# A change to a kernel

A Trainium2 kernel in raw Bass. Each change is traced through the code before it is run; then its result is given, and at the end why.

## The inputs

From the reference program:

~~~python
kernel_name = 'mk_seq_postln_d1_jaxref_r8_e10f01'
~~~

The reference program's inputs, by name, type and shape:

~~~text
L0_attn_x: float32 [8, 512, 128]
L0_attn_Wq: float32 [128, 128]
L0_attn_bq: float32 [128]
L0_attn_Wk: float32 [128, 128]
L0_attn_bk: float32 [128]
L0_attn_Wv: float32 [128, 128]
L0_attn_bv: float32 [128]
L0_attn_Wo: float32 [128, 128]
L0_attn_bo: float32 [128]
L0_attn_phase_modulators: float32 [16, 16]
L0_attn_interference_weights: float32 [16]
L0_ffn_index_b: int32 [256]
L0_ffn_index_t: int32 [256]
L0_ffn_sw1: float32 [64, 128]
L0_ffn_sb1: float32 [64]
L0_ffn_sw2: float32 [64, 128]
L0_ffn_sb2: float32 [64]
L0_ffn_sw3: float32 [128, 64]
L0_ffn_sb3: float32 [128]
L0_ffn_s_ln_g: float32 [64]
L0_ffn_s_ln_b: float32 [64]
L0_ffn_sg_w: float32 [1, 128]
L0_ffn_sg_b: float32 [1]
L0_ffn_eg_w: float32 [8, 128]
L0_ffn_eg_b: float32 [8]
L0_ffn_exp_bias: float32 [8]
L0_ffn_ew1: float32 [8, 64, 128]
L0_ffn_eb1: float32 [8, 64]
L0_ffn_ew2: float32 [8, 64, 128]
L0_ffn_eb2: float32 [8, 64]
L0_ffn_ew3: float32 [8, 128, 64]
L0_ffn_eb3: float32 [8, 128]
L0_ffn_sel_ln_g: float32 [64]
L0_ffn_sel_ln_b: float32 [64]
~~~

## The kernel

This version passes the check below. Parts that the changes do not touch are left out, as marked.

~~~python
from contextlib import ExitStack
import numpy as np
import concourse.bass as bass
from concourse import mybir
ALU = mybir.AluOpType
ACT = mybir.ActivationFunctionType
AX = mybir.AxisListType
F32 = mybir.dt.float32
F32R = mybir.dt.float32r
I32 = mybir.dt.int32
I16 = mybir.dt.int16
BF16 = mybir.dt.bfloat16
P = 128
B, S, E = 8, 512, 128
H, D = 16, 8
W = 16
HID = 64
EXPERTS = 8
M = 256
NB = 4
NG = B // NB
T = S // P
GT = NB * T
NT = B * T
UNITS = NG * H
L = 32
SCALE = float(1.0 / np.sqrt(D))
EPS = 1e-5
MAGIC = float(1.5 * 2 ** 23)
TWO_PI_PARTS = (6.28125, 0.0019350051879882812, 3.019916050561733e-07)
RSQRT_MAGIC = float(0x5f3759df)
NEWTON_STEPS = 3
SLOTS = 3
W_GROUPS = [(0, 3), (3, 3), (6, 3), (9, 3), (12, 3), (15, 1)]
DVE_KT = 2
X_BATCHES = 2
X_COLS = X_BATCHES * S
PIECES = DVE_KT * NB // X_BATCHES
LOG2_E = float(np.log2(np.e))
BIASED_MAGIC = float(1.5 * 2 ** 23 + 127)
LOWEST_Y = -126.0
EXP2 = (1.0000000005541674, 0.6931472057372656, 0.24022646890630472, 0.05550328776967869, 0.009618488957523083,
        0.00133999312182961, 0.00015345811891707452)
PIECE_LINKS = 3 + len(EXP2) - 1
FIRST_LINKS = 5
PIECE_STEPS = {2: (0, 0), 4: (0, 1), 7: (1, 0), 8: (1, 1), 10: (2, 0), 12: (2, 1), 13: (3, 0), 14: (3, 1)}
PRODUCT_STEPS = {5: 0, 9: 1, 13: 2, 15: 3}
NWG = len(W_GROUPS)
FIRST_OF = {w0: g for g, (w0, n) in enumerate(W_GROUPS)}
LAST_OF = {w0 + n - 1: g for g, (w0, n) in enumerate(W_GROUPS)}
SLOT_OF = {w: w - w0 for w0, n in W_GROUPS for w in range(w0, w0 + n)}
R_S = 3 * D
R_AUG = R_S + 2
HIGH_BITS = -4096
PREP_LINKS = 6
A = D + 1
VPAD = (SLOTS - 1) * A
LOOP_TILES, LOOP_CHUNKS = 2, GT // 2
TAIL_TILES, TAIL_CHUNKS = 4, GT // 4
HALF = TAIL_CHUNKS // 2
KERR = 2.7e-18 * 1e6
COS_ONE = 2.0 ** -12 / KERR * 0.99
B_LINKS = 5
E_LOADS = 16 * 11
ALL_STORED = 16 * (1 + LOOP_CHUNKS + 2)
MOE_DONE = 7
FF_STEPS = {12: 1, 13: 2, 15: 3, 16: 4, 19: 5, 28: 6, 30: 7}
FF_EXP_STEP = 18
def postln_kernel(nc, a):
    with ExitStack() as ctx:
        def sb(name, shape, dt=F32):
            return ctx.enter_context(nc.sbuf_tensor(name, shape, dt))
        def sem(name):
            return ctx.enter_context(nc.semaphore(name))
        x_group = sb("x_group", [P, NB * S])
        comb = sb("comb", [P, NT, E])
        s_t = sb("s_t", [P, 2, T * NB * S])
        x_rows = s_t[:, 1, 0:NT * E].rearrange("p (j e) -> p j e", e=E)
        probs = sb("probs", [P, 2, T * NB * S])
        weighted = sb("weighted", [P, W, GT * D])
        x_next = weighted[:].rearrange("p w n -> p (w n)")
        o_sb = sb("o_sb", [P, 2, S])
        q_t = sb("q_t", [P, S])
        k_t = sb("k_t", [P, S])
        v_t = sb("v_t", [P, S])
        q_s = sb("q_s", [P, S], F32R)
        k_s = sb("k_s", [P, S], F32R)
        low_rows = sb("low_rows", [P, 2, 2])
        m_pad = sb("m_pad", [P, T, P])
        v_pad = sb("v_pad", [P, 2, GT, A + 2 * VPAD])
        r_z = sb("r_z", [P, GT * SLOTS])
        x_y = sb("x_y", [P, X_COLS])
        x_p = sb("x_p", [P, X_COLS])
        x_2k = sb("x_2k", [P, X_COLS], BF16)
        c2_last = sb("c2_last", [P, H])
        high = x_y[:].rearrange("p (i s) -> p i s", i=2)
        ident = sb("ident", [P, P])
        w_qkv = sb("w_qkv", [P, 3, E])
        b_qkv = sb("b_qkv", [P, 3, H])
        w_head = sb("w_head", [P, 2, 3, L])
        b_head = sb("b_head", [P, 2, 3])
        c2 = sb("c2", [P, W, H])
        c2_head = sb("c2_head", [P, 2, W])
        iw = sb("iw", [P, W])
        half_pi = sb("half_pi", [P, 1])
        pm = probs[:, 1, 0:4 * W * H].rearrange("p (k n) -> p k n", k=4)
        w_o = sb("w_o", [P, E])
        sw12 = comb[:, NT - 1, :]
        sw12_t = sb("sw12_t", [P, 2 * HID])
        sw3 = comb[:, NT - 3:NT - 1, :].rearrange("p a (c h) -> p a c h", h=HID)
        sw3_t = sb("sw3_t", [P, 2, P])
        rows = sb("rows", [P, 5, E])
        BO, SB12, SB3, LN_S, LN_X = range(5)
        class Chunk:
            WIDTHS = (E, E, E, E, E, HID, HID, 6, 1, 1, 1, 1, 1)
            def __init__(self, k, buffers):
                self.k, self.buffers = k, buffers
                (self.xr, self.xb, self.tt, self.y, self.x1, self.u, self.e,
                 self.stats, self.mean, self.var, self.rstd, self.nt, self.shift) = buffers
                self.h, self.x1b = self.xr, self.y
            def part(self, t0, k):
                return Chunk(k, [b[:, t0:t0 + k, :] for b in self.buffers])
        def new_chunk(k, take):
            return Chunk(k, [take(k * n).rearrange("p (k n) -> p k n", k=k) for n in Chunk.WIDTHS])
        loop_memory = sb("loop_memory", [P, LOOP_TILES * sum(Chunk.WIDTHS)])
        loop_taken = [0]
        def from_loop_memory(n):
            loop_taken[0] += n
            return loop_memory[:, loop_taken[0] - n:loop_taken[0]]
        loop_chunk = new_chunk(LOOP_TILES, from_loop_memory)
        comb_chunk = loop_chunk.tt
        x_bo = x_group[:].rearrange("p (k e) -> p k e", e=E)
        flat_probs = probs[:].rearrange("p a n -> p (a n)")
        flat_s = s_t[:].rearrange("p a n -> p (a n)")
        taken = [0]
        def scratch(n):
            taken[0] += n
            return flat_s[:, taken[0] - n:taken[0]]
        MT = M // P
        EC = EXPERTS * HID // P
        tail_taken = [0]
        def from_tail_memory(n):
            if tail_taken[0] + n > 2 * T * NB * S:
                return scratch(n)
            tail_taken[0] += n
            return flat_probs[:, tail_taken[0] - n:tail_taken[0]]
        tail = new_chunk(GT + 2 * MT, from_tail_memory)
        rest, moe = tail.part(0, GT), tail.part(GT, 2 * MT)
        ew = scratch(3 * EC * P).rearrange("p (i c d) -> p i c d", i=3, c=EC)
        ew_t = scratch((3 * EC + 1) * P).rearrange("p (c d) -> p c d", d=P)
# ... lines 151 to 154 left out
        G = 1 + EXPERTS
# ... lines 156 to 180 left out
        psum = ctx.enter_context(nc.psum_tensor("psum", [P, 8, S], F32))
# ... lines 182 to 185 left out
        def products_of(wg):
            return psum[:, 7, :] if wg == NWG - 1 else o_ps[wg % 2]
        names = ("x_loaded x2_loaded sw3_zeroed w_loaded ffw_loaded pm_loaded xg_loaded masks_zeroed b_loaded masks_ready low_step xn_stored m_ready "
                 "i_loaded i_ready e_loaded e_zeroed ew_turned ew_ready gathered scattered m_pe m_dve m_act "
                 "x_squared b_step st_shared  r_ready r_max ones_ready w_summed bound_chain flag_ready "
                 "c_free c_staged c_proj c_qkv c_vturned c_v c_scores c_angle c_cos c_max c_exp c_sum c_turned "
                 "c_copied c_out c_tile c_chain "
                 "c2_step cos_done x_turned x_copied staged proj_done qkv_ready scores_done max_done mrow_done "
                 "qa_ready st_done st_copied exp_done pv_done o_copied ot_done rz_done norm_done comb_done prep_chain chain "
                 "ffw_turned ffw_ready xr_loaded xb_ready cs_ready x1_ready x1_stored y2_ready out_stored "
                 "ff_pe1 ff_pe2 ff_pe3 ff_pe4 ff_pe6 ff_pe7 ff_dve1 ff_dve3 ff_dve4 ff_dve5 ff_dve6 ff_exp "
                 "x1b_ready ln_ready x1_act tt_act piece_ready piece_used piece_chain u_act y2_act").split()
        s = {n: sem(n) for n in names}
        x_dram = a["L0_attn_x"].rearrange("b (t p) e -> p (b t) e", p=P)
        out_dram = a["out"].rearrange("b (t p) e -> p (b t) e", p=P)
        x1_dram = a["x1"].rearrange("(j p) e -> p j e", p=P)
        def on_all(ap, n):
            return ap.rearrange("(o n) -> o n", o=1).broadcast_to([P, n])
        def chunk_of(c):
            return tail.part(c * TAIL_TILES, TAIL_TILES), LOOP_CHUNKS + c, GT + c * TAIL_TILES
        def tail_bank(stage, c):
            return psum[:, {1: (0, 1, 2, 3), 2: (4, 5, 6, 7), 3: (0, 1, 2, 3), 4: (4, 5, 6, 7), 6: (0, 1, 2, 3), 7: (7, 0, 1, 2)}[stage][c], :]
        def one_way(eng):
            eng.wait_ge(s["flag_ready"], 1)
            return eng.value_load(flag[0:1, 0:1], min_val=0, max_val=1)
        class Linked:
            def __init__(self, dve, chain, base):
                self.dve, self.chain, self.base, self.n = dve, chain, base, 0
            def __call__(self, ins):
                self.n += 1
                ins.then_inc(self.chain, 1)
                self.dve.wait_ge(self.chain, self.base + self.n)
        C_WAVE = 12
        C_TILE = W * C_WAVE
        C_UNIT = T * C_TILE
# ... lines 221 to 254 left out
        def cos_act(act):
            with act.Fori(0, UNITS) as u:
                for qt in range(T):
                    with act.Fori(0, W) as w:
                        t1 = (u * T + qt) * W + w + 1
                        act.wait_ge(s["c_angle"], t1)
                        nc.scalar.activation(wave[2], wave[1], ACT.Sin, bias=half_pi[:, 0:1], scale=-1.0).then_inc(s["c_cos"], 1)
                        act.wait_ge(s["c_max"], t1)
                        for b in range(NB):
                            last = nc.scalar.activation(wave[3][:, b, :], wave[2][:, b, :], ACT.Exp, bias=cos_small[:, 0, b:b + 1],
                                                        accum_out=cos_small[:, 1, b:b + 1])
                        last.then_inc(s["c_exp"], 1)
# ... lines 267 to 319 left out
        def _(sp):
# ... lines 321 to 345 left out
            with sp.Fori(0, LOOP_CHUNKS) as k:
                tile = bass.ds(k * LOOP_TILES, LOOP_TILES)
                sp.dma_start(loop_chunk.xr, x_dram[:, tile, :]).then_inc(s["xr_loaded"], 16)
                sp.wait_ge(s["x1_ready"], k + 1)
                sp.dma_start(x1_dram[:, tile, :], loop_chunk.x1).then_inc(s["x1_stored"], 16)
                sp.wait_ge(s["y2_ready"], k + 2)
                sp.dma_start(out_dram[:, tile, :], loop_chunk.y).then_inc(s["out_stored"], 16)
            with sp.If(fast == 1):
                sp.wait_ge(s["proj_done"], UNITS + 1)
# ... lines 355 to 369 left out
            for ready, act_ready, dram, src, stored in (("x1_ready", "x1_act", x1_dram, rest.x1, "x1_stored"),
                                                        ("y2_ready", "y2_act", out_dram, rest.y, "out_stored")):
                n = HALF * TAIL_TILES
                sp.wait_ge(s[ready], LOOP_CHUNKS + HALF + (1 if ready == "y2_ready" else 0))
                sp.dma_start(dram[:, GT:GT + n, :], src[:, 0:n, :]).then_inc(s[stored], 16)
                sp.wait_ge(s[act_ready], TAIL_CHUNKS - HALF)
# ... lines 376 to 379 left out
        def _(pool):
# ... lines 381 to 385 left out
            def stage(n, p, done=s["staged"]):
                h = n % H
                for part in range(3):
                    m = 2 if part else 3
                    nc.gpsimd.tensor_copy(w_head[:, p, 0:m, part * D:(part + 1) * D], w_qkv[:, 0:m, bass.ds(h * D, D)])
                nc.gpsimd.tensor_copy(b_head[:, p, :], b_qkv[:, :, bass.ds(h, 1)])
                nc.gpsimd.tensor_copy(c2_head[:, p, :], c2[:, :, bass.ds(h, 1)]).then_inc(done, 1)
            def add_rows(ch, k, loaded):
                pool.wait_ge(s["xr_loaded"], loaded)
                nc.gpsimd.tensor_tensor(ch.xb, ch.xr, rows[:, BO:BO + 1, :].broadcast_to([P, ch.k, E]), ALU.add) \
                    .then_inc(s["xb_ready"], 1)
            def add_sb3(ch, k, ready=None):
                pool.wait_ge(*(ready or (s["x1_ready"], k + 1)))
                nc.gpsimd.tensor_tensor(ch.x1b, ch.x1, rows[:, SB3:SB3 + 1, :].broadcast_to([P, ch.k, E]), ALU.add) \
                    .then_inc(s["x1b_ready"], 1)
# ... lines 401 to 408 left out
            with pool.If(fast == 1):
                for g in range(NG):
# ... lines 411 to 413 left out
                    with pool.Fori(g * H // 2, (g + 1) * H // 2) as i:
                        for half in range(2):
                            pool.wait_ge(s["exp_done"], (i * 2 + half) * W + 1)
                            stage(i * 2 + half + 1, 1 - half)
                            if g == 1 and half == 0:
                                k = i - H // 2
                                pool.wait_ge(s["y2_ready"], k + 1)
                                nc.gpsimd.tensor_copy(comb_chunk, comb[:, bass.ds(k * LOOP_TILES, LOOP_TILES), :]) \
                                    .then_inc(s["cs_ready"], 1)
                                add_rows(loop_chunk, k, k * 16 + 16)
                                add_sb3(loop_chunk, k)
            with pool.Else():
                pool.wait_ge(s["st_copied"], T)
# ... lines 427 to 431 left out
                with pool.Fori(0, LOOP_CHUNKS) as k:
                    pool.wait_ge(s["c_free"], UNITS + 1)
                    pool.wait_ge(s["y2_ready"], k + 1)
                    nc.gpsimd.tensor_copy(comb_chunk, comb[:, bass.ds(k * LOOP_TILES, LOOP_TILES), :]) \
                        .then_inc(s["cs_ready"], 1)
                    add_rows(loop_chunk, k, k * 16 + 16)
                    add_sb3(loop_chunk, k)
            pool.wait_ge(s["xr_loaded"], 16 * (LOOP_CHUNKS + 1))
            nc.gpsimd.tensor_tensor(x_bo, x_bo, rows[:, BO:BO + 1, :].broadcast_to([P, GT, E]), ALU.add).then_inc(s["xb_ready"], 1)
# ... lines 441 to 445 left out
            for c in range(TAIL_CHUNKS):
                add_sb3(*chunk_of(c)[:2], (s["x1_act"], c - HALF + 1) if c >= HALF else None)
            pool.wait_ge(s["m_dve"], MOE_DONE)
            pool.wait_ge(s["out_stored"], ALL_STORED)
# ... lines 450 to 454 left out
        def _(act):
# ... lines 456 to 473 left out
            def exp_of_h(ch, k):
                act.wait_ge(s["ff_dve4"], k + 1)
                nc.scalar.activation(ch.e, ch.h[:, :, 0:HID], ACT.Exp, scale=-1.0).then_inc(s["ff_exp"], 1)
            fast = one_way(act)
            with act.If(fast == 1):
                for g in range(NG):
                    with act.Fori(g * H // 2, (g + 1) * H // 2) as i:
                        for p in range(2):
# ... lines 482 to 484 left out
                            for w in range(W):
                                if g == 1 and p * W + w == FF_EXP_STEP:
                                    exp_of_h(loop_chunk, i - H // 2)
                                act.wait_ge(s["pv_done"], u * W + (w + 1))
                                n0 = DVE_KT * NB * S if w == W - 1 else 0
                                nc.scalar.activation(probs[:, w % 2, n0:], s_t[:, p, n0:], ACT.Exp,
                                                     scale=c2_head[:, p, w:w + 1]).then_inc(s["exp_done"], 1)
            with act.Else():
                cos_act(act)
                with act.Fori(0, LOOP_CHUNKS) as k:
                    exp_of_h(loop_chunk, k)
            def copy_tile(stage, c, done, n=TAIL_TILES):
                ch, k, t0 = chunk_of(c)
                act.wait_ge(s[f"ff_pe{stage}"], k + 1)
                nc.scalar.activation(ch.tt[:, 0:n, :].rearrange("p k e -> p (k e)"), tail_bank(stage, c)[:, 0:n * E], ACT.Copy) \
                    .then_inc(s[done], 1)
            def scale_tiles(src, dst, chunks, done):
                for c in chunks:
                    for j in range(c * TAIL_TILES, (c + 1) * TAIL_TILES):
                        last = nc.scalar.activation(dst[:, j, :], src[:, j, :], ACT.Identity, bias=tail.shift[:, j, :],
                                                    scale=tail.rstd[:, j, :])
                    last.then_inc(s[done], 1)
# ... lines 507 to 520 left out
            act.wait_ge(s["m_dve"], 3)
            nc.scalar.activation(moe.e, moe.h[:, :, 0:HID], ACT.Exp, scale=-1.0).then_inc(s["m_act"], 1)
            act.wait_ge(s["m_dve"], 4)
            nc.scalar.activation(pair, pair, ACT.Exp).then_inc(s["m_act"], 1)
            act.wait_ge(s["ln_ready"], 2)
            scale_tiles(tail.u, tail.u, range(0, HALF), "u_act")
            for c in range(TAIL_CHUNKS):
                copy_tile(6, c, "ff_dve6", TAIL_TILES // 2)
            act.wait_ge(s["ln_ready"], 3)
            scale_tiles(tail.xb, tail.y, range(HALF, TAIL_CHUNKS), "y2_act")
        def in_parts(link, which, done):
            for i, src, dst in which:
                last = nc.vector.tensor_scalar(high[:, i, :].bitcast(I32), src[:].bitcast(I32), HIGH_BITS, None, ALU.bitwise_and)
            link(last)
            for i, src, dst in which:
                last = nc.vector.tensor_scalar(high[:, i, :], high[:, i, :], low_rows[:, i, 1:2], None, ALU.mult)
            link(last)
            for i, src, dst in which:
                last = nc.vector.scalar_tensor_tensor(out=dst[:], in0=src[:], scalar=low_rows[:, i, 0:1], in1=high[:, i, :],
                                                      op0=ALU.mult, op1=ALU.add)
            last.then_inc(done, 1)
        def piece_dve(dve, piece, half, u, p, h):
            n = u * PIECES + piece
            link = Linked(dve, s["piece_chain"], n * PIECE_LINKS + half * FIRST_LINKS)
            a = [c * (-1) ** i for i, c in enumerate(EXP2)]
            def horner(c):
                link(nc.vector.scalar_tensor_tensor(out=x_p[:], in0=x_p[:], scalar=c, in1=x_y[:], op0=ALU.add, op1=ALU.mult))
            if half == 0:
                scores = s_t[:, p, piece * X_COLS:(piece + 1) * X_COLS]
                link(nc.vector.tensor_scalar(x_y[:], scores, c2_last[:, bass.ds(h, 1)], LOWEST_Y, ALU.mult, ALU.max))
                dve.wait_ge(s["piece_used"], n + 1)
                link(nc.vector.tensor_scalar(x_p[:], x_y[:], BIASED_MAGIC, None, ALU.add))
                low_halves = x_p[:].bitcast(I16).rearrange("p (n o) -> p n o", o=2)[:, :, 0:1]
                nc.vector.tensor_scalar(x_2k[:].bitcast(I16).rearrange("p (n o) -> p n o", o=1), low_halves, 7, None,
                                        ALU.logical_shift_left)
                link(nc.vector.scalar_tensor_tensor(out=x_y[:], in0=x_p[:], scalar=BIASED_MAGIC, in1=x_y[:],
                                                    op0=ALU.subtract, op1=ALU.subtract))
                link(nc.vector.tensor_scalar(x_p[:], x_y[:], a[-1], None, ALU.mult))
                horner(a[-2])
            else:
                for c in a[-3:0:-1]:
                    horner(c)
                nc.vector.scalar_tensor_tensor(out=x_p[:], in0=x_p[:], scalar=a[0], in1=x_2k[:],
                                               op0=ALU.add, op1=ALU.mult).then_inc(s["piece_ready"], 1)
            assert link.n == (PIECE_LINKS - FIRST_LINKS if half else FIRST_LINKS), link.n
        def piece_pe(pe, piece, u, p):
            pe.wait_ge(s["piece_ready"], u * PIECES + (piece + 1))
            if piece == 0:
                pe.wait_ge(s["o_copied"], u * NWG + 2)
            kt, b0 = piece * X_BATCHES // NB, piece * X_BATCHES % NB
            for i in range(X_BATCHES):
                b = b0 + i
                last = nc.tensor.matmul(products_of(NWG - 1)[L * b:L * b + SLOTS * A, :], v_pad[:, p, b * T + kt, VPAD:VPAD + SLOTS * A],
                                        x_p[:, i * S:(i + 1) * S], start=(kt == 0), stop=False)
            last.then_inc(s["piece_used"], 1)
        def prep_pe(pe, step, n, p, group, first=False):
            def banks(j):
                return psum[:, 4:8, :] if first and j % 2 else prep
            if step == 1:
                pe.wait_ge(s["staged"], n + 1)
                if not first:
                    pe.wait_ge(s["st_copied"], n * T)
                if not first:
                    pe.wait_ge(s["xg_loaded"], group * 16 + 16)
                for i in range(3):
                    for b in range(NB):
# ... lines 587 to 589 left out
            if 2 <= step < 2 + T:
                qt = step - 2
                if qt == 0 or (first and qt == 1):
                    pe.wait_ge(s["qkv_ready"], n + 1)
                else:
                    pe.wait_ge(s["max_done"], n * T + (qt - 1 if first else qt))
                for b in range(NB):
                    last = nc.tensor.matmul(banks(qt)[:, b, :], q_s[L * b:L * b + R_S, qt * P:(qt + 1) * P],
# ... lines 598 to 606 left out
            if 4 + T <= step < 4 + 2 * T:
                kt = step - 4 - T
                if kt == 0 or (first and kt == 1):
                    pe.wait_ge(s["qa_ready"], n + 1)
                elif first:
                    pe.wait_ge(s["st_shared" if kt % 2 else "st_copied"], kt // 2)
                else:
                    pe.wait_ge(s["st_copied"], n * T + kt)
                for b in range(NB):
                    last = nc.tensor.matmul(banks(kt)[:, b, :], k_s[L * b:L * b + R_AUG, kt * P:(kt + 1) * P],
                                            q_s[L * b:L * b + R_AUG, :], start=True, stop=True)
                last.then_inc(s["st_done"], 1)
        def prep_dve(dve, step, n, p, first=False):
            def banks(j):
                return psum[:, 4:8, :] if first and j % 2 else prep
            if step == 1:
                dve.wait_ge(s["proj_done"], n + 1)
                link = Linked(dve, s["prep_chain"], n * PREP_LINKS)
                nc.vector.tensor_scalar(v_t[:], prep[:, 2, :], b_head[:, p, 2:3], None, ALU.add)
                nc.vector.tensor_scalar(q_t[:], prep[:, 0, :], b_head[:, p, 0:1], SCALE, ALU.add, ALU.mult)
                link(nc.vector.tensor_scalar(k_t[:], prep[:, 1, :], b_head[:, p, 1:2], None, ALU.add))
                in_parts(link, ((0, q_t, q_s), (1, k_t, k_s)), s["qkv_ready"])
            if 2 <= step < 2 + T:
                qt = step - 2
                dve.wait_ge(s["scores_done"], n * T + (qt + 1))
                nc.vector.tensor_reduce(m_pad[:, qt, :].rearrange("p (b l) -> p b l", l=L)[:, :, R_S:R_S + 1],
                                        banks(qt), AX.X, ALU.max, negate=True).then_inc(s["max_done"], 1)
                if qt == T - 1:
                    dve.wait_ge(s["max_done"], n * T + T)
                    cols = m_pad[:].rearrange("p t (b l) -> p t b l", l=L)
                    nc.vector.tensor_copy(cols[:, :, :, R_S + 1], cols[:, :, :, R_S]).then_inc(s["m_ready"], 1)
            if step == 2 + T:
                dve.wait_ge(s["mrow_done"], n + 1)
                nc.vector.tensor_copy(v_pad[:, p, :, VPAD:VPAD + A].rearrange("p (b t) e -> p t b e", b=NB),
                                      prep[:, 1, :].rearrange("p (t b l) -> p t b l", t=T, b=NB)[:, :, :, 0:A])
                link = Linked(dve, s["prep_chain"], n * PREP_LINKS + PREP_LINKS // 2)
                link(nc.vector.tensor_tensor(q_t[:], prep[:, 0, :], q_t[:], ALU.add))
                in_parts(link, ((0, q_t, q_s),), s["qa_ready"])
            if 4 + T <= step < 4 + 2 * T:
                kt = step - 4 - T
                if not (first and kt % 2):
                    dve.wait_ge(s["st_done"], n * T + (kt + 1))
                    nc.vector.tensor_copy(s_t[:, p, kt * NB * S:(kt + 1) * NB * S],
                                          banks(kt).rearrange("p b q -> p (b q)")) \
                        .then_inc(s["st_copied"], 1 + T // 2 if first and kt == T - 2 else 1)
        def tile_of(bank, j, n=E):
            return bank[:, j * E:j * E + n]
        def ff_pe(pe, stage, ch, k, bank, source=None, ready=None):
            if stage == 1:
                for j in range(ch.k):
                    last = nc.tensor.transpose(tile_of(bank, j), source[:, j, :], ident[:])
                last.then_inc(s["ff_pe1"], 1)
            if stage == 2:
                pe.wait_ge(s["ff_dve1"], k + 1)
                for j in range(ch.k):
                    last = nc.tensor.matmul(tile_of(bank, j), ch.tt[:, j, :], w_o[:], start=True, stop=True)
                last.then_inc(s["ff_pe2"], 1)
            if stage == 3:
                pe.wait_ge(*(ready or (s["x1_ready"], k + 1)))
                for j in range(ch.k):
# ... lines 667 to 684 left out
        def silu_times(link, ch):
            nc.vector.tensor_tensor(ch.u, ch.h[:, :, 0:HID], ch.h[:, :, HID:E], ALU.mult)
            link(nc.vector.tensor_scalar(ch.e, ch.e, 1.0, None, ALU.add))
            link(nc.vector.reciprocal(ch.e, ch.e))
            link(nc.vector.tensor_tensor(ch.u, ch.u, ch.e, ALU.mult))
        def tile_stats(ch, src):
            for j in range(ch.k):
                last = nc.vector.bn_stats(ch.stats[:, j, :], src[:, j, :])
            return last
        def rstd_of(link, ch, n):
            var, y, t = ch.var, ch.rstd, ch.nt
            mean_e, sq_e, mean_o, sq_o = (ch.stats[:, :, i:i + 1] for i in (1, 2, 4, 5))
            nc.vector.tensor_tensor(ch.mean, mean_e, mean_o, ALU.add)
            nc.vector.tensor_tensor(t, mean_e, mean_o, ALU.subtract)
            link(nc.vector.tensor_tensor(var, sq_e, sq_o, ALU.add))
            nc.vector.tensor_scalar(ch.mean, ch.mean, 0.5, None, ALU.mult)
            nc.vector.tensor_scalar(var, var, 1.0 / n, EPS, ALU.mult, ALU.add)
            link(nc.vector.scalar_tensor_tensor(out=y, in0=t, scalar=0.25, in1=t, op0=ALU.mult, op1=ALU.mult))
            link(nc.vector.tensor_tensor(var, var, y, ALU.add))
            link(nc.vector.tensor_scalar(t.bitcast(I32), var.bitcast(I32), 1, None, ALU.logical_shift_right))
            link(nc.vector.tensor_scalar(y.bitcast(I32), t.bitcast(I32), -1.0, RSQRT_MAGIC, ALU.mult, ALU.add))
            for _ in range(NEWTON_STEPS):
                link(nc.vector.scalar_tensor_tensor(out=t, in0=y, scalar=-0.5, in1=y, op0=ALU.mult, op1=ALU.mult))
                link(nc.vector.tensor_tensor(t, t, var, ALU.mult))
                link(nc.vector.scalar_tensor_tensor(out=y, in0=t, scalar=1.5, in1=y, op0=ALU.add, op1=ALU.mult))
        def scaled(ch, src, dst):
            for j in range(ch.k):
                last = nc.vector.tensor_scalar(dst[:, j, :], src[:, j, :], ch.mean[:, j, :], ch.rstd[:, j, :],
                                               ALU.subtract, ALU.mult)
            return last
        def normalised(link, ch, src, n, dst, done=None):
            link(tile_stats(ch, src))
            rstd_of(link, ch, n)
            last = scaled(ch, src, dst)
            if done is not None:
                last.then_inc(done, 1)
            else:
                link(last)
        def ff_dve(dve, stage, ch, k, bank, link):
# ... lines 724 to 758 left out
        CHUNK_LINKS = 2 * LINKS_2 + LINKS_5
        STAGES = (1, 2, 3, 4, 5, 6, 7)
        def experts_weights_pe(pe):
            pe.wait_ge(s["e_loaded"], E_LOADS)
            for i in range(3):
                for c in range(EC):
                    nc.tensor.transpose(tile_of(psum[:, i, :], c), ew[:, i, c, :], ident[:])
            nc.tensor.transpose(psum[:, 3, 0:G], gate_rows[0:G, :], ident[0:G, 0:G]).then_inc(s["ew_turned"], 1)
# ... lines 767 to 783 left out
        def experts_turn_pe(pe):
            pe.wait_ge(s["m_dve"], 5)
            nc.tensor.transpose(tile_of(psum[:, 6, :], 0), moe.u[:, 0:MT, :].rearrange("p a h -> p (a h)"), ident[:])
            for j in range(MT):
                for c in range(EC):
                    nc.tensor.transpose(tile_of(psum[:, 4 + j, :], c), zx[:, j, c, :], ident[:])
                last = nc.tensor.transpose(tile_of(psum[:, 6, :], 1 + j), zx[:, j, EC, :], ident[:])
            last.then_inc(s["m_pe"], 1)
        def experts_down_pe(pe):
            pe.wait_ge(s["m_dve"], 6)
            for j in range(MT):
                nc.tensor.matmul(tile_of(psum[:, 3, :], j), moe.tt[:, 0, :], sw3_t[:, j, :], start=True, stop=True)
            for j in range(MT):
                for c in range(EC + 1):
                    last = nc.tensor.matmul(tile_of(psum[:, 3, :], MT + j), zx_t[:, j, c, :], ew_t[:, 2 * EC + c, :],
                                            start=(c == 0), stop=(c == EC))
            last.then_inc(s["m_pe"], 1)
        def wide(ap, n):
            return ap.broadcast_to([P, MT, n])
        def two(bank):
            return bank[:, 0:MT * E].rearrange("p (j e) -> p j e", e=E)
        mask = chosen.rearrange("p j (e o) -> p j e o", o=1).broadcast_to([P, MT, EXPERTS, HID])
        def experts_hidden_dve(dve, link):
            def by_expert(ap):
                return ap.rearrange("p j (e h) -> p j e h", h=HID)
# ... lines 809 to 857 left out
        def experts_sum_dve(dve, link):
            dve.wait_ge(s["m_pe"], 5)
            link(nc.vector.tensor_tensor(moe.xb[:, 0:MT, :], two(psum[:, 3, :]), wide(rows[:, SB3:SB3 + 1, :], E), ALU.add))
            for j in range(MT):
                last = nc.vector.scalar_tensor_tensor(out=moe.xb[:, j, :], in0=moe.xb[:, j, :], scalar=pair[:, j, 0:1],
                                                      in1=moe.x1[:, j, :], op0=ALU.mult, op1=ALU.add)
            link(last)
            for j in range(MT):
                last = nc.vector.scalar_tensor_tensor(out=moe.xb[:, j, :], in0=tile_of(psum[:, 3, :], MT + j), scalar=pair[:, j, 1:2],
                                                      in1=moe.xb[:, j, :], op0=ALU.mult, op1=ALU.add)
            link(last)
        def tail_dve(dve):
            link = Linked(dve, s["chain"], LOOP_CHUNKS * CHUNK_LINKS)
            chunks = [chunk_of(c)[:2] for c in range(TAIL_CHUNKS)]
            def src(stage, c):
                return tail_bank(stage, c).rearrange("p (k e) -> p k e", e=E)
            def shifts(ch):
                nc.vector.scalar_tensor_tensor(out=ch.shift, in0=ch.mean, scalar=-1.0, in1=ch.rstd,
                                               op0=ALU.mult, op1=ALU.mult).then_inc(s["ln_ready"], 1)
# ... lines 877 to 908 left out
            for at, op, done in ((0, ALU.mult, None), (HID, ALU.add, s["ff_dve5"])):
                last = nc.vector.tensor_tensor(expert.u, expert.u, wide(rows[:, LN_X:LN_X + 1, at:at + HID], HID), op)
                last = nc.vector.tensor_tensor(shared.u, shared.u, rows[:, LN_S:LN_S + 1, at:at + HID].broadcast_to([P, GT + MT, HID]), op)
                if done is None:
                    link(last)
                else:
                    last.then_inc(done, TAIL_CHUNKS)
                    dve.wait_ge(done, LOOP_CHUNKS + TAIL_CHUNKS)
# ... lines 917 to 921 left out
            experts_sum_dve(dve, link)
            done = tail.part(0, GT + MT)
            link(tile_stats(done, done.xb))
            rstd_of(link, done, E)
            shifts(done)
            for ch, k in chunks[:HALF]:
                scaled(ch, ch.xb, ch.y).then_inc(s["y2_ready"], 1)
            experts = tail.part(GT, MT)
            scaled(experts, experts.xb, experts.y).then_inc(s["m_dve"], 1)
        @block.tensor
        def _(pe):
            def turn_x(g):
                pe.wait_ge(s["x_loaded" if g == 0 else "x2_loaded"], 16)
                for q in range(4):
                    n = g * 4 + q
                    if q >= 2:
                        pe.wait_ge(s["x_copied"], n - 1)
                    for j in range(4):
                        last = nc.tensor.transpose(psum[:, 4 + q % 2, j * P:(j + 1) * P], x_rows[:, n * 4 + j, :], ident[:])
                    last.then_inc(s["x_turned"], 1)
# ... lines 942 to 957 left out
            with pe.If(fast == 1):
                for g in range(NG):
                    with pe.Fori(g * H // 2, (g + 1) * H // 2) as i:
                        for p in range(2):
                            u = i * 2 + p
                            def turn_products(wg):
                                n1 = u * NWG + (wg + 1)
                                pe.wait_ge(s["o_copied"], n1 + 2)
                                pe.wait_ge(s["norm_done"], n1)
                                for qt in range(T):
                                    last = nc.tensor.transpose(psum[:, 6, qt * P:(qt + 1) * P],
                                                               o_sb[:, wg % 2, qt * P:(qt + 1) * P], ident[:])
                                last.then_inc(s["ot_done"], 1)
                            for w in range(W):
                                if w in PRODUCT_STEPS:
                                    piece_pe(pe, PRODUCT_STEPS[w], u, p)
                                pe.wait_ge(s["exp_done"], u * W + (w + 1))
                                if w in FIRST_OF:
                                    wg = FIRST_OF[w]
                                    pe.wait_ge(s["o_copied"], u * NWG + (wg + 1))
                                c0 = VPAD - A * SLOT_OF[w]
                                for kt in range(DVE_KT if w == W - 1 else 0, T):
                                    for b in range(NB):
                                        at = (kt * NB + b) * S
# ... lines 982 to 985 left out
                                last.then_inc(s["pv_done"], 1)
                                prep_pe(pe, w, u + 1, 1 - p, 1 if g == 1 else (i * 2 + p + 1) // H)
                                if g == 1 and p * W + w in FF_STEPS:
                                    stage = FF_STEPS[p * W + w]
                                    if stage == 1:
                                        pe.wait_ge(s["cs_ready"], i - H // 2 + 1)
                                    if stage in (1, 6):
                                        pe.wait_ge(s["st_copied"], (u + 1) * T + T)
                                    ff_pe(pe, stage, loop_chunk, i - H // 2, ff_bank, comb_chunk)
                                if w in FIRST_OF and w > 0:
                                    turn_products(wg - 1)
                            turn_products(NWG - 1)
            with pe.Else():
                cos_pe(pe)
                with pe.Fori(0, LOOP_CHUNKS) as k:
                    pe.wait_ge(s["cs_ready"], k + 1)
                    for stage in STAGES:
                        ff_pe(pe, stage, loop_chunk, k, ff_bank, comb_chunk)
            pe.wait_ge(s["comb_done"], UNITS)
            pe.wait_ge(s["y2_ready"], LOOP_CHUNKS + 1)
            for stage in (1, 2, 3, 4, 6, 7):
# ... lines 1007 to 1014 left out
                for c in range(TAIL_CHUNKS):
                    ch, k, t0 = chunk_of(c)
                    ready = {3: (s["x1_act"], c - HALF + 1), 4: (s["tt_act"], c - HALF + 1)}[stage] if stage in (3, 4) and c >= HALF else None
                    ff_pe(pe, stage, ch, k, tail_bank(stage, c), comb[:, t0:t0 + ch.k, :], ready)
            experts_down_pe(pe)
        @block.vector
        def _(dve):
# ... lines 1022 to 1030 left out
            dve.wait_ge(s["c2_step"], 2)
            for i, part in enumerate(TWO_PI_PARTS):
                nc.vector.scalar_tensor_tensor(out=pm[:, 0, :], in0=pm[:, 1, :], scalar=-part, in1=pm[:, 0, :],
                                               op0=ALU.mult, op1=ALU.add).then_inc(s["c2_step"], 1)
                dve.wait_ge(s["c2_step"], 3 + i)
# ... lines 1036 to 1039 left out
            def copy_x(g):
                for q in range(4):
                    dve.wait_ge(s["x_turned"], g * 4 + q + 1)
                    nc.vector.tensor_copy((x_group[:], x_next)[g][:, q * S:(q + 1) * S], psum[:, 4 + q % 2, :]).then_inc(s["x_copied"], 1)
            by_batch = ident[:].rearrange("p (b l) -> p b l", l=L)
            dve.wait_ge(s["masks_ready"], 1)
            link = Linked(dve, s["b_step"], 0)
            for i in range(2):
                nc.vector.tensor_reduce(row_dim[:, i, :], by_batch[:, :, 0:3 * D].rearrange("p b (m d) -> p d b m", d=D), AX.XY, ALU.add)
# ... lines 1049 to 1056 left out
            link(nc.vector.tensor_tensor(b_qkv[:, 1:3, :], b_qkv[:, 1:3, :], no_dim.broadcast_to([P, 2, H]), ALU.add))
            assert link.n == B_LINKS, link.n
            copy_x(0)
            dve.wait_ge(s["w_loaded"], 16 * 3)
            w_qk = w_qkv[:, 0:2, :].rearrange("p i e -> p (i e)")
            nc.vector.tensor_tensor(w_sq, w_qk, w_qk, ALU.mult).then_inc(s["ones_ready"], 1)
            link = Linked(dve, s["low_step"], 0)
            nc.vector.tensor_reduce(low_rows[:, 0, 0:1], by_batch[:, :, 2 * D:3 * D], AX.XY, ALU.add)
            nc.vector.tensor_reduce(low_rows[:, 0, 1:2], by_batch[:, :, R_S + 1:R_S + 2], AX.XY, ALU.add)
# ... lines 1066 to 1068 left out
            dve.wait_ge(s["w_summed"], 1)
            nc.vector.tensor_copy(w_sums, psum[:, 7, 0:2 * E])
            def bound_of_scores():
                link = Linked(dve, s["bound_chain"], 0)
                link(nc.vector.tensor_tensor(b_sq, b_rows[:, 0:2, :], b_rows[:, 0:2, :], ALU.mult))
                dve.wait_ge(s["r_max"], 1)
                link(nc.vector.scalar_tensor_tensor(out=w_sums, in0=w_sums, scalar=x_sq[:, NT:NT + 1],
                                                    in1=b_sq.rearrange("p i e -> p (i e)"), op0=ALU.mult, op1=ALU.add))
                link(nc.vector.tensor_reduce(by_head, w_sums.rearrange("p (i h d) -> p i h d", i=2, d=D), AX.X, ALU.add))
                link(nc.vector.tensor_tensor(by_head[:, 0, :], by_head[:, 0, :], by_head[:, 1, :], ALU.mult))
                link(nc.vector.tensor_reduce(by_head[:, 1, 0:1], by_head[:, 0, :], AX.X, ALU.max))
                nc.vector.tensor_scalar(flag[:], by_head[:, 1, 0:1], COS_ONE / (4 * SCALE * SCALE), None, ALU.is_le) \
                    .then_inc(s["flag_ready"], 1)
            for step in range(W):
                prep_dve(dve, step, 0, 0, first=True)
                if step == 3:
                    dve.wait_ge(s["x_squared"], 1)
                    nc.vector.tensor_reduce(x_sq[:, NT:NT + 1], x_sq[:, 0:NT], AX.X, ALU.max).then_inc(s["r_ready"], 1)
                if step == 1:
                    nc.vector.memset(v_pad[:], 0.0)
                    nc.vector.memset(r_z[:], 0.0).then_inc(s["pv_done"], 2)
                    nc.vector.memset(o_sb[:, 0, 0:1], 0.0).then_inc(s["norm_done"], 1)
                    nc.vector.memset(loop_chunk.nt, 0.0).then_inc(s["y2_ready"], 1)
                    nc.vector.memset(cos_small[:], 0.0).then_inc(s["c_free"], 1)
                    nc.vector.memset(loop_chunk.rstd, 0.0).then_inc(s["x1_stored"], 16)
                    nc.vector.memset(loop_chunk.mean, 0.0).then_inc(s["out_stored"], 16)
                if step == 8:
                    bound_of_scores()
            for e in range(EXPERTS):
                nc.vector.memset(order[:, e:e + 1], float(EXPERTS - e))
            dve.wait_ge(s["i_loaded"], 32)
            nc.vector.scalar_tensor_tensor(out=index[:, 2, :], in0=index[:, 0, :], scalar=float(S), in1=index[:, 1, :],
                                           op0=ALU.mult, op1=ALU.add).then_inc(s["i_ready"], 1)
            copy_x(1)
            dve.wait_ge(s["x_copied"], 8)
            nc.vector.memset(psum[:, 4:6, :], 0.0)
            dve.wait_ge(s["xn_stored"], 16)
            dve.wait_ge(s["ffw_turned"], 1)
            nc.vector.tensor_copy(sw12_t[:], psum[:, 7, 0:P])
            nc.vector.tensor_copy(sw3_t[:].rearrange("p a n -> p (a n)"), psum[:, 7, P:3 * P]).then_inc(s["ffw_ready"], 1)
            dve.wait_ge(s["ffw_ready"], 1)
            nc.vector.memset(psum[:, 7, :], 0.0).then_inc(s["o_copied"], 2)
            dve.wait_ge(s["c2_step"], 7)
# ... lines 1112 to 1115 left out
            with dve.If(fast == 1):
                for g in range(NG):
                    with dve.Fori(g * H // 2, (g + 1) * H // 2) as i:
                        link = Linked(dve, s["chain"], (i - H // 2) * CHUNK_LINKS)
                        for p in range(2):
                            u = i * 2 + p
                            def weigh(wg):
                                w0, n = W_GROUPS[wg]
                                n1 = u * NWG + (wg + 1)
                                dve.wait_ge(s["ot_done"], n1)
                                ot = ot_ps[:, :, 0:n * A].rearrange("p j (r e) -> p j r e", e=A)
                                rz = r_z[:, 0:GT * n].rearrange("p (j r) -> p j r", r=n)
                                nc.vector.reciprocal(rz, ot[:, :, :, D]).then_inc(s["rz_done"], 1)
                                dve.wait_ge(s["rz_done"], n1 * 2 - 1)
                                nc.vector.tensor_tensor(rz, rz, iw[:, w0:w0 + n].rearrange("p (o r) -> p o r", o=1)
                                                        .broadcast_to([P, GT, n]), ALU.mult).then_inc(s["rz_done"], 1)
                                dve.wait_ge(s["rz_done"], n1 * 2)
                                nc.vector.tensor_tensor(
                                    weighted[:, w0:w0 + n, :].rearrange("p r (j d) -> p j r d", d=D), ot[:, :, :, 0:D],
                                    rz.rearrange("p j (r o) -> p j r o", o=1).broadcast_to([P, GT, n, D]),
                                    ALU.mult).then_inc(s["norm_done"], 1)
                            for w in range(W):
                                if w in LAST_OF:
                                    wg = LAST_OF[w]
                                    dve.wait_ge(s["pv_done"], u * W + (w + 3))
                                    nc.vector.tensor_copy(o_sb[:, wg % 2, :], products_of(wg)).then_inc(s["o_copied"], 1)
                                prep_dve(dve, w, u + 1, 1 - p)
                                if w in PIECE_STEPS:
                                    piece_dve(dve, *PIECE_STEPS[w], u, p, u - g * H)
                                if w in FIRST_OF and w > 0:
                                    weigh(FIRST_OF[w] - 1)
                                m = p * W + w
                                if g == 1 and m in FF_STEPS:
                                    ff_dve(dve, FF_STEPS[m], loop_chunk, i - H // 2, ff_bank, link)
                            weigh(NWG - 1)
                            dve.wait_ge(s["norm_done"], u * NWG + (NWG + 1))
                            nc.vector.tensor_reduce(
                                comb[:, bass.ds(g * GT, GT), bass.ds((u - g * H) * D, D)].rearrange("p (b t) e -> p t b e", b=NB),
                                weighted[:].rearrange("p w (t b d) -> p t b d w", t=T, b=NB), AX.X, ALU.add) \
                                .then_inc(s["comb_done"], 1)
                        if g == 1:
                            assert link.n == CHUNK_LINKS, (link.n, CHUNK_LINKS)
            with dve.Else():
                cos_dve(dve)
                with dve.Fori(0, LOOP_CHUNKS) as k:
                    link = Linked(dve, s["chain"], k * CHUNK_LINKS)
                    for stage in STAGES:
                        ff_dve(dve, stage, loop_chunk, k, ff_bank, link)
            tail_dve(dve)
_INS = ['L0_attn_x', 'L0_attn_Wq', 'L0_attn_bq', 'L0_attn_Wk', 'L0_attn_bk', 'L0_attn_Wv', 'L0_attn_bv', 'L0_attn_Wo',
# ... lines 1166 to 1169 left out
_OUT = (8, 512, 128)
def kernel(**inputs):
# ... lines 1172 to 1177 left out
    for name in _INS:
        x = _np.ascontiguousarray(inputs[name])
        arrays[f"in_{name}_dram"] = x
        args[name] = nc.dram_tensor(f"in_{name}_dram", x.shape, _mybir.dt.from_np(x.dtype), kind="ExternalInput").ap()
    args["x1"] = nc.dram_tensor("x1_dram", (4096, 128), _mybir.dt.float32, kind="Internal").ap()
    args["x_next"] = nc.dram_tensor("x_next_dram", (128, 2048), _mybir.dt.float32, kind="Internal").ap()
    args["out"] = nc.dram_tensor("out_0_dram", _OUT, _mybir.dt.float32, kind="ExternalOutput").ap()
# ... lines 1185 to 1188 left out
~~~

## The check

Each version is built for the chip and then run in the instruction-level simulator with its race detector on. The run must end, and the outputs must be finite and agree with the reference within bounds. A version can fail by a data race, a semaphore race, a deadlock, NaN or inf, wrong values, a read of memory that it has not written, or a refusal by the build. The simulator fills memory that was never written with NaN and refuses most reads of bytes that still belong to an earlier tile. The race detector takes semaphore waits and drains, with what follows from them, as order. Queue order serves between TensorE's matmuls and transposes, except in the row-tile case below; on another engine it does not order a compute instruction's write after an earlier compute instruction's read, whatever the distance. It also counts as data races, when nothing orders them, two engines on one PSUM bank and 32-partition quadrant, reads included; two matmuls from different row tiles of one tiling mode into one bank and quadrant; and two Pool instructions in which different Q7 cores both read or both write the same 16 partitions, the cores being counted from each operand's start partition. A wait on an engine's compute instruction covers its earlier compute instructions. Most reads of SBUF or PSUM bytes last written under another tensor's name are refused, padding included.

## Change 1, to the kernel above

~~~diff
--- before.py
+++ after.py
@@ -41,10 +41,10 @@
 LOWEST_Y = -126.0
 EXP2 = (1.0000000005541674, 0.6931472057372656, 0.24022646890630472, 0.05550328776967869, 0.009618488957523083,
         0.00133999312182961, 0.00015345811891707452)
-PIECE_LINKS = 3 + len(EXP2) - 1
-FIRST_LINKS = 5
-PIECE_STEPS = {2: (0, 0), 4: (0, 1), 7: (1, 0), 8: (1, 1), 10: (2, 0), 12: (2, 1), 13: (3, 0), 14: (3, 1)}
-PRODUCT_STEPS = {5: 0, 9: 1, 13: 2, 15: 3}
+PART_LINKS = (0, 4, 7, 9)
+PIECE_STEPS = {0: (0, 0), 2: (0, 1), 3: (0, 2), 4: (1, 0), 5: (1, 1), 7: (1, 2), 8: (2, 0), 9: (2, 1), 10: (2, 2),
+               11: (3, 0), 12: (3, 1), 13: (3, 2)}
+PRODUCT_STEPS = {4: 0, 8: 1, 11: 2, 14: 3}
 NWG = len(W_GROUPS)
 FIRST_OF = {w0: g for g, (w0, n) in enumerate(W_GROUPS)}
 LAST_OF = {w0 + n - 1: g for g, (w0, n) in enumerate(W_GROUPS)}
@@ -64,7 +64,7 @@
 E_LOADS = 16 * 11
 ALL_STORED = 16 * (1 + LOOP_CHUNKS + 2)
 MOE_DONE = 7
-FF_STEPS = {12: 1, 13: 2, 15: 3, 16: 4, 19: 5, 28: 6, 30: 7}
+FF_STEPS = {12: 1, 13: 2, 15: 3, 16: 4, 22: 5, 28: 6, 30: 7}
 FF_EXP_STEP = 18
 def postln_kernel(nc, a):
     with ExitStack() as ctx:
@@ -93,7 +93,7 @@
         x_p = sb("x_p", [P, X_COLS])
         x_2k = sb("x_2k", [P, X_COLS], BF16)
         c2_last = sb("c2_last", [P, H])
-        high = x_y[:].rearrange("p (i s) -> p i s", i=2)
+        high = o_sb
         ident = sb("ident", [P, P])
         w_qkv = sb("w_qkv", [P, 3, E])
         b_qkv = sb("b_qkv", [P, 3, H])
@@ -539,13 +539,14 @@
                 last = nc.vector.scalar_tensor_tensor(out=dst[:], in0=src[:], scalar=low_rows[:, i, 0:1], in1=high[:, i, :],
                                                       op0=ALU.mult, op1=ALU.add)
             last.then_inc(done, 1)
-        def piece_dve(dve, piece, half, u, p, h):
+        def piece_dve(dve, piece, part, u, p, h):
             n = u * PIECES + piece
-            link = Linked(dve, s["piece_chain"], n * PIECE_LINKS + half * FIRST_LINKS)
+            link = Linked(dve, s["piece_chain"], n * PART_LINKS[3] + PART_LINKS[part])
             a = [c * (-1) ** i for i, c in enumerate(EXP2)]
-            def horner(c):
-                link(nc.vector.scalar_tensor_tensor(out=x_p[:], in0=x_p[:], scalar=c, in1=x_y[:], op0=ALU.add, op1=ALU.mult))
-            if half == 0:
+            def horner(*coefficients):
+                for c in coefficients:
+                    link(nc.vector.scalar_tensor_tensor(out=x_p[:], in0=x_p[:], scalar=c, in1=x_y[:], op0=ALU.add, op1=ALU.mult))
+            if part == 0:
                 scores = s_t[:, p, piece * X_COLS:(piece + 1) * X_COLS]
                 link(nc.vector.tensor_scalar(x_y[:], scores, c2_last[:, bass.ds(h, 1)], LOWEST_Y, ALU.mult, ALU.max))
                 dve.wait_ge(s["piece_used"], n + 1)
@@ -555,14 +556,14 @@
                                         ALU.logical_shift_left)
                 link(nc.vector.scalar_tensor_tensor(out=x_y[:], in0=x_p[:], scalar=BIASED_MAGIC, in1=x_y[:],
                                                     op0=ALU.subtract, op1=ALU.subtract))
-                link(nc.vector.tensor_scalar(x_p[:], x_y[:], a[-1], None, ALU.mult))
-                horner(a[-2])
-            else:
-                for c in a[-3:0:-1]:
-                    horner(c)
+                link(nc.vector.tensor_scalar(x_p[:], x_y[:], a[6], None, ALU.mult))
+            if part == 1:
+                horner(a[5], a[4], a[3])
+            if part == 2:
+                horner(a[2], a[1])
                 nc.vector.scalar_tensor_tensor(out=x_p[:], in0=x_p[:], scalar=a[0], in1=x_2k[:],
                                                op0=ALU.add, op1=ALU.mult).then_inc(s["piece_ready"], 1)
-            assert link.n == (PIECE_LINKS - FIRST_LINKS if half else FIRST_LINKS), link.n
+            assert PART_LINKS[part] + link.n == PART_LINKS[part + 1]
         def piece_pe(pe, piece, u, p):
             pe.wait_ge(s["piece_ready"], u * PIECES + (piece + 1))
             if piece == 0:
@@ -626,6 +627,7 @@
                 nc.vector.tensor_scalar(q_t[:], prep[:, 0, :], b_head[:, p, 0:1], SCALE, ALU.add, ALU.mult)
                 link(nc.vector.tensor_scalar(k_t[:], prep[:, 1, :], b_head[:, p, 1:2], None, ALU.add))
                 in_parts(link, ((0, q_t, q_s), (1, k_t, k_s)), s["qkv_ready"])
+                dve.wait_ge(s["qkv_ready"], n + 1)
             if 2 <= step < 2 + T:
                 qt = step - 2
                 dve.wait_ge(s["scores_done"], n * T + (qt + 1))
@@ -642,6 +644,7 @@
                 link = Linked(dve, s["prep_chain"], n * PREP_LINKS + PREP_LINKS // 2)
                 link(nc.vector.tensor_tensor(q_t[:], prep[:, 0, :], q_t[:], ALU.add))
                 in_parts(link, ((0, q_t, q_s),), s["qa_ready"])
+                dve.wait_ge(s["qa_ready"], n + 1)
             if 4 + T <= step < 4 + 2 * T:
                 kt = step - 4 - T
                 if not (first and kt % 2):
@@ -1087,7 +1090,7 @@
                 if step == 1:
                     nc.vector.memset(v_pad[:], 0.0)
                     nc.vector.memset(r_z[:], 0.0).then_inc(s["pv_done"], 2)
-                    nc.vector.memset(o_sb[:, 0, 0:1], 0.0).then_inc(s["norm_done"], 1)
+                    nc.vector.memset(loop_chunk.var, 0.0).then_inc(s["norm_done"], 1)
                     nc.vector.memset(loop_chunk.nt, 0.0).then_inc(s["y2_ready"], 1)
                     nc.vector.memset(cos_small[:], 0.0).then_inc(s["c_free"], 1)
                     nc.vector.memset(loop_chunk.rstd, 0.0).then_inc(s["x1_stored"], 16)
@@ -1135,13 +1138,13 @@
                                     rz.rearrange("p j (r o) -> p j r o", o=1).broadcast_to([P, GT, n, D]),
                                     ALU.mult).then_inc(s["norm_done"], 1)
                             for w in range(W):
+                                if w in PIECE_STEPS:
+                                    piece_dve(dve, *PIECE_STEPS[w], u, p, u - g * H)
                                 if w in LAST_OF:
                                     wg = LAST_OF[w]
                                     dve.wait_ge(s["pv_done"], u * W + (w + 3))
                                     nc.vector.tensor_copy(o_sb[:, wg % 2, :], products_of(wg)).then_inc(s["o_copied"], 1)
                                 prep_dve(dve, w, u + 1, 1 - p)
-                                if w in PIECE_STEPS:
-                                    piece_dve(dve, *PIECE_STEPS[w], u, p, u - g * H)
                                 if w in FIRST_OF and w > 0:
                                     weigh(FIRST_OF[w] - 1)
                                 m = p * W + w
~~~

### Trace

1. Hunks in order.
- Constants: `PART_LINKS = (0, 4, 7, 9)` replaces two link counts. `PIECE_STEPS` splits each piece into three parts and starts at w = 0. `PRODUCT_STEPS` becomes 4, 8, 11, 14.
- `FF_STEPS`: stage 5 moves from m = 19 to m = 22.
- `high = o_sb` replaces a view of `x_y`; both are [P, 2, 512] fp32.
- `piece_dve`: three parts on `piece_chain`, `x_y`, `x_p`, `x_2k`.
- `prep_dve`: own waits on `qkv_ready` and `qa_ready` after `in_parts`.
- The `norm_done` seed moves from a memset of `o_sb` to one of `loop_chunk.var`.
- The piece call moves ahead of the `LAST_OF` copy.

2. Links and coefficients. Part 0 links `x_y`, `x_p`, `x_y`, `x_p`: 4. Part 1 links three Horner steps: 7. Part 2 links two: 9. Piece n starts at 9n, and the old total was 5 + 4 = 9. `a` has seven entries; a[6], a[5], a[4], a[3], a[2], a[1], a[0] are used in the old order, so the values are the same. The assert holds for every part.

3. `o_sb` as scratch at w = 1. `in_parts` writes both halves. The last readers are `turn_products(4)` on half 0 and `turn_products(5)` on half 1 of the previous unit. Vector has waited in `weigh(4)` at w = 15 and in `weigh(NWG - 1)` after the loop, through `dve.wait_ge(s["ot_done"], n1)`. Both transposes are therefore complete. The next writer of half 0 is the copy at w = 2; can it overtake the last read of `high`? The new `dve.wait_ge(s["qkv_ready"], n + 1)` stands before it and covers that read.

4. `o_sb` at w = 6 (step 2 + T). Only i = 0 is used, so half 0. Group 0 was copied there at w = 2 and turned by TensorE at w = 3, and `weigh(0)` at w = 3 waited for that. Group 1, copied at w = 5, sits in half 1 and is still being turned at w = 6, but half 1 is not touched. The next write of half 0 is group 2 at w = 8, behind the new `qa_ready` wait. The copy overwrites all 512 columns, so no scratch value reaches a transpose. The view has the same tensor name, and its `bitcast(I32)` is 4 bytes to 4 bytes.

5. First preparation, n = 0. Its `in_parts` at steps 1 and 6 write `o_sb` with the same waits (`qkv_ready` 1, `qa_ready` 1). The old seed memset would have written `o_sb[:, 0, 0:1]`; it now writes `loop_chunk.var`, which `rstd_of` rewrites much later on the same engine, after waits on Vector's own later increments such as `norm_done`. The count of `norm_done` stays 1.

6. Does any piece wait on TensorE work that needs a later piece? `piece_used` is awaited at n + 1, the previous piece's use given a seed of 1 (the seed's line is left out but unchanged).
- w = 4, piece 1: TensorE must pass `piece_pe(0)` at the start of its w = 4. That needs `piece_ready` from part (0, 2) at w = 3, and TensorE's w = 3 needs group 0's copy (Vector w = 2) and `max_done` from w = 2. All are earlier.
- w = 8, piece 2: `piece_pe(1)` at TensorE w = 8 needs part (1, 2) at w = 7. TensorE's w = 6 turn needs the w = 5 copy and `norm_done` from `weigh(0)`.
- w = 11, piece 3: `piece_pe(2)` at TensorE w = 11 needs part (2, 2) at w = 10; TensorE's w = 10 needs `st_copied` n·T + 2 from Vector w = 9.
- `piece_pe(3)` at w = 14 needs part (3, 2) at w = 13. Piece 0 of the next unit needs that use, which comes before the previous unit's w = 15 copy.

Partly unseen `prep_pe` step 6 keeps its old place. No cycle appears in the printed waits.

7. Buffer reuse. `x_y` is written before the `piece_used` wait; its last reader is a linked Horner step of the previous piece. `x_p` and `x_2k` are written after that wait. The previous final instruction raised `piece_ready`, TensorE waited for it and then raised `piece_used`, so both the Vector and the TensorE reads are done.

8. Scores at w = 0. Piece 0 reads `s_t[:, p, 0:1024]`, key tile 0, copied by Vector at w = 8 of the unit before. Previously the `proj_done` wait at w = 1 lay in between. Is the w = 0 read now unordered? Vector waits on its own `rz_done` and `norm_done` from w = 12 on, and a wait on an instruction covers the earlier ones, so all copies are complete. In unit 0, tile 0 was copied at preparation step 8, before the later `dve.wait_ge(s["ffw_ready"], 1)` on Vector's own increment. Pieces 2 and 3 read tile 1, which in the first preparation Vector does not copy; the `pv_done` wait at w = 2 reaches back through `exp_done` to ScalarE. Should another engine have made that copy, its ordering rests on unseen lines, though TensorE's later preparation steps also depend on it. The overwrite of `s_t[:, p]` comes at w = 8 of the next unit, after linked reads.

9. `c2_last` at unit 0, w = 0. The first piece instruction reads it before its `piece_used` wait. Formerly links at w = 1 came first, covering any earlier Vector write. The producer lies in left-out lines, most likely near 1112 to 1115, which also may hold a wait. The Trainium skill's Vector page warns that a same-engine read-after-write without a semaphore can be stale, so an unwaited producer there would be a race. The printed lines do not show one, so this stays a residual risk and not a finding.

10. PSUM bank 7. `piece_pe(0)` at w = 4 waits `o_copied` ≥ 6u + 2, i.e. all six copies of the previous unit. Pieces 0 and 1 have kt = 0 and start four different quadrants; pieces 2 and 3 add kt = 1; the w = 15 products follow in TensorE order. As the Trainium skill's PSUM page states, `first_mm` clears only the bank and quadrants it writes, so the piece 1 start leaves batches 0 and 1 alone. The Vector copy at w = 15 waits for `pv_done`.

11. Stage 5 at m = 22. `FF_EXP_STEP` is 18, so the exponentials come earlier; stage 6 is at 28. No `ff_pe5` semaphore exists, and stage order 4, 5, 6 is kept, so the `chain` counts agree. The body of `ff_dve` is partly unseen; its buffers belong to `loop_chunk`, whose reload waits on `y2_ready` after stage 7. The tail and the Else branch keep their stage order.

12. Weighing. No printed line yields a cycle, a wrong value or an unordered access. The riskiest new access is the w = 1 scratch write into `o_sb`, closed by `dve.wait_ge(s["ot_done"], n1)` in `weigh` before it and by the `qkv_ready` wait after it. The unseen ordering of `c2_last` at the very first piece is the main remaining doubt; it would show as a data race. The forecast is a pass.

Verdict before the run: it passes the check (chance of passing: 70 in 100).

### Result

The version passed the check.

## Why change 1 passed

A near version failed with a data race:

~~~text
RaceCondition: Single-core race (core 0)
WRITE(o_sb) without proper synchronization with prior op READ(o_sb) which is DVE instruction #39, but this WRITE is only synchronized with DVE instructions through #38.
Prior Instruction I-3408 : DVE TensorScalarPtr wait:S[prep_chain]>=3 out=[dt.float32r@q_s_set:[[512, 128], [1, 512]]] in=[dt.float32@q_t_set:[[512, 128], [1, 512]], dt.float32@low_rows_set:[[4, 128], [1, 1]], dt.float32@o_sb_set:[[1024, 128], [1, 512]]] op0=AluOpType.mult reverse0=False op1=AluOpType.add reverse1=False apply_transpose=False is_tensor_scalar_addr=False is_scalar_tensor_tensor=True is_tensor_tensor_scan=False negate_second_output=False 
[cut]
~~~

From that version to this one:

~~~diff
--- before.py
+++ after.py
@@ -628,4 +628,5 @@
                 link(nc.vector.tensor_scalar(k_t[:], prep[:, 1, :], b_head[:, p, 1:2], None, ALU.add))
                 in_parts(link, ((0, q_t, q_s), (1, k_t, k_s)), s["qkv_ready"])
+                dve.wait_ge(s["qkv_ready"], n + 1)
             if 2 <= step < 2 + T:
                 qt = step - 2
@@ -644,4 +645,5 @@
                 link(nc.vector.tensor_tensor(q_t[:], prep[:, 0, :], q_t[:], ALU.add))
                 in_parts(link, ((0, q_t, q_s),), s["qa_ready"])
+                dve.wait_ge(s["qa_ready"], n + 1)
             if 4 + T <= step < 4 + 2 * T:
                 kt = step - 4 - T
@@ -1089,5 +1091,5 @@
                     nc.vector.memset(v_pad[:], 0.0)
                     nc.vector.memset(r_z[:], 0.0).then_inc(s["pv_done"], 2)
-                    nc.vector.memset(o_sb[:, 0, 0:1], 0.0).then_inc(s["norm_done"], 1)
+                    nc.vector.memset(loop_chunk.var, 0.0).then_inc(s["norm_done"], 1)
                     nc.vector.memset(loop_chunk.nt, 0.0).then_inc(s["y2_ready"], 1)
                     nc.vector.memset(cos_small[:], 0.0).then_inc(s["c_free"], 1)
~~~

The change puts the `in_parts` scratch into `o_sb`, so a write of `o_sb` close behind must be ordered after its last read. The tightest place is the first preparation: right after step 1, the near version ran `nc.vector.memset(o_sb[:, 0, 0:1], 0.0)`. The message's prior instruction waits for `prep_chain` 3, reads `o_sb` and `low_rows`, and writes `q_s`: the closing operation for i = 0 at n = 0. Vector had waited only through #38, and the read is #39. The write is likely that memset, since the pair's second half is cut.

This version has two guards: `dve.wait_ge(s["qkv_ready"], n + 1)` directly after `in_parts`, and the memset moved to `loop_chunk.var`. By the code either alone removes this fault, the wait by ordering the pair and the move by taking its write off `o_sb` (not run). In the kernel before the change `high` lay in `x_y`, so the memset followed no `o_sb` read. The deciding rule is the checker's, stated with the check: Vector queue order does not order a write after an earlier read.

Inside the loop, the linked Horner steps of part (0, 1) at w = 2 and the piece links at w = 7 and 8 also precede the next copies into half 0, so both added waits are second guards there (not run).

On a chip. No chip run of this version is shown, and a pass in the simulator leaves that open.

The trace in hindsight. Steps 3 and 5 decided it: step 3 names the `qkv_ready` wait that covers the last `high` read, and step 5 sees the seed leave `o_sb`. Step 5 did not say that the old memset was the first write after that read, which is where the near version likely failed. Step 3 also left out that the linked Horner steps at w = 2 precede the copy. The pass settles, for the checker, step 9's doubt over `c2_last` and step 8's over tile 1 of `s_t`; both rested on left-out lines, as did parts of steps 6 and 11.

To carry over. When scratch is moved onto a buffer that already has other writers, list every write to it, one-off seed memsets included, and find between the last scratch read and each write a wait that covers that read, even on one Vector queue.
